# A change to a kernel

A Trainium2 kernel in Tile for eight cores. Each change is traced through the code before it is run; then its result is given, and at the end why.

## The inputs

From the reference program:

~~~python
kernel_name = 'mk_recurrent_d2_jaxref_r8_56ee85'
~~~

The reference program's inputs, by name, type and shape, before any split over the cores:

~~~text
L0_attn_x: bfloat16 [4, 1024, 128]
L0_attn_Wq: bfloat16 [128, 128]
L0_attn_Wk: bfloat16 [128, 128]
L0_attn_Wv: bfloat16 [128, 128]
L0_attn_Wproj: bfloat16 [128, 128]
L0_attn_lq1: bfloat16 [8]
L0_attn_lk1: bfloat16 [8]
L0_attn_lq2: bfloat16 [8]
L0_attn_lk2: bfloat16 [8]
L0_ffn_w_gate: bfloat16 [352, 128]
L0_ffn_w_up: bfloat16 [352, 128]
L0_ffn_w_down: bfloat16 [128, 352]
L1_attn_Wq: bfloat16 [128, 128]
L1_attn_Wk: bfloat16 [128, 128]
L1_attn_Wv: bfloat16 [128, 128]
L1_attn_Wo: bfloat16 [128, 128]
L1_attn_norm_const: bfloat16 [1, 16, 1, 1]
L1_ffn_wg: bfloat16 [8, 128]
L1_ffn_w1: bfloat16 [8, 256, 128]
L1_ffn_w3: bfloat16 [8, 256, 128]
L1_ffn_w2: bfloat16 [8, 128, 256]
~~~

## The kernel

This version passes the check below.

~~~python
import math
import numpy as np
import ml_dtypes
import concourse.bass as bass
from concourse import mybir
ACT = mybir.ActivationFunctionType
ALU = mybir.AluOpType
AX = mybir.AxisListType
F32 = mybir.dt.float32
F16 = mybir.dt.float16
BF = mybir.dt.bfloat16
I32 = mybir.dt.int32
LAMBDA_INIT = 0.8 - 0.6 * math.exp(-0.3 * 4)
RMS_EPS = float(np.finfo(np.float32).eps)
RSQRT_MAGIC = float(0x5F3759DF)
GRID_MAGIC = 1.5 * 2.0**22
ALL = ("core_a", "core_b", "hbm")
def input_shard_spec():
    return {
        "L0_attn_x": (("core_a", "core_b"), None, None),
        "L0_ffn_w_gate": (ALL, None),
        "L0_ffn_w_up": (ALL, None),
        "L0_ffn_w_down": (ALL, None),
        "L1_ffn_w1": (ALL, None, None),
        "L1_ffn_w3": (ALL, None, None),
        "L1_ffn_w2": (ALL, None, None),
    }
def _tables():
    inv_freq = 1.0 / 10000.0 ** (np.arange(0, 8, 2, dtype=np.float32) / 8)
    fr = np.outer(np.arange(1024, dtype=np.float32), inv_freq)
    cos, sin = np.cos(fr), np.sin(fr)
    dyn = np.zeros((2, 128, 12 * 128 + 128 + 64), np.float16)
    p = np.arange(128)
    for h in range(2):
        own = np.where(p < 64, 2 * p + h, 2 * (p - 64) + 1 - h)
        for j in range(4):
            for s in range(3):
                tok = (2 * j + s) * 128 + own if s < 2 else 2 * (128 * j + p) + h
                b = (3 * j + s) * 64
                dyn[h, :, b : b + 64] = np.tile(np.repeat(cos[tok], 4, axis=1), (1, 4))
                dyn[h, :, 768 + b : 832 + b] = np.tile(np.repeat(sin[tok], 4, axis=1), (1, 4))
        dyn[h, own, 1536 + p] = 1.0
        q = 2 * np.arange(64) + h
        dyn[h, :, 1664:1728] = np.where(own[:, None] <= q[None, :], 0.0, -30000.0)
    return dyn
def kernel(tc, ins, outs):
    nc = tc.nc
    V, S, T, P = nc.vector, nc.scalar, nc.tensor, nc.gpsimd
    I = ins
    out = outs[0]
    dyn_d = nc.inline_tensor(_tables(), name="dyn_tab")
    stat = np.zeros((128, 128 + 16 + 128), np.float32)
    stat[:, :128] = np.eye(128)
    pp_ = np.arange(128)
    for i in range(16):
        stat[:, 128 + i] = 4 * (pp_ // 32) + pp_ % 4 == i
    stat[:, 144:272] = (pp_[:, None] // 8 == pp_[None, :] // 8)
    stat_d = nc.inline_tensor(stat, name="stat_tab")
    eyes = np.concatenate([np.eye(128).astype(ml_dtypes.bfloat16).view(np.float16), np.eye(128).astype(np.float16)], axis=1)
    eyes_d = nc.inline_tensor(eyes, name="eye_tab")
    import contextlib
    with contextlib.ExitStack() as es:
        cp = es.enter_context(tc.sbuf_pool(name="const", bufs=1))
        wk = es.enter_context(tc.sbuf_pool(name="work", bufs=2))
        pts = es.enter_context(tc.sbuf_pool(name="pts", bufs=3))
        psS = es.enter_context(tc.psum_pool(name="psS", bufs=2))
        psO = es.enter_context(tc.psum_pool(name="psO", bufs=1))
        psM = es.enter_context(tc.psum_pool(name="psM", bufs=1))
        cnt = [0]
        def ct(shape, dt, name):
            return cp.tile(shape, dt, name=name)
        def wt(shape, dt, name, bufs=None):
            return wk.tile(shape, dt, name=name, tag=name, **({"bufs": bufs} if bufs else {}))
        def lane(tag):
            def alloc(shape, dt):
                cnt[0] += 1
                return psM.tile(shape, dt, name=f"{tag}{cnt[0]}", tag=tag)
            return alloc
        pa, pb, pc = lane("pa"), lane("pb"), lane("pc")
        def tt(E, out, a, b, op=ALU.mult):
            E.tensor_tensor(out=out, in0=a, in1=b, op=op)
        def ts(E, out, a, s1, op0, s2=None, op1=None):
            if op1 is None:
                E.tensor_scalar(out=out, in0=a, scalar1=s1, scalar2=None, op0=op0)
            else:
                E.tensor_scalar(out=out, in0=a, scalar1=s1, scalar2=s2, op0=op0, op1=op1)
        def stt(out, a, s, b, op0, op1, acc=None):
            V.scalar_tensor_tensor(out=out, in0=a, scalar=s, in1=b, op0=op0, op1=op1, accum_out=acc)
        def rsqrt(dst, x, n, iters=2, tag="rs"):
            y = wt([128, n], I32, tag + "y")
            a = wt([128, n], F32, tag + "a")
            ts(V, y[:], x.bitcast(I32), 1, ALU.logical_shift_right)
            ts(V, y[:], y[:], -1.0, ALU.mult, RSQRT_MAGIC, ALU.add)
            yf = y[:].bitcast(F32)
            for it in range(iters):
                tt(V, a[:], yf, yf)
                stt(a[:], a[:], -0.5, x, ALU.mult, ALU.mult)
                stt(dst if it == iters - 1 else yf, a[:], 1.5, yf, ALU.add, ALU.mult)
        x = I["L0_attn_x"]
        xk = ct([128, 8, 128], BF, "xk")
        xv = x[0].rearrange("(k p) c -> p k c", p=128)
        nc.sync.dma_start(out=xk[:, 0:2], in_=xv[:, 0:2])
        eyes_t = ct([128, 256], F16, "eyes")
        nc.scalar.dma_start(out=eyes_t[:], in_=eyes_d[:, :])
        idb = eyes_t[:, 0:128].bitcast(BF)
        idh = eyes_t[:, 128:256]
        wraw = {}
        def load(E, key, src, shape=(128, 128)):
            t = ct(list(shape), BF, "raw_" + key)
            E.dma_start(out=t[:], in_=src)
            wraw[key] = t
        for n in ("Wv", "Wk", "Wq"):
            load(nc.scalar, n, I["L0_attn_" + n][:, :])
        warm = ct([128, 1], F32, "warm")
        V.memset(warm[:], 0.0)
        S.activation(warm[:], warm[:], ACT.Exp)
        hS = nc.sync.snap(nc.sync.partition_id() & 1)
        dyn = ct([128, 1728], F16, "dyn")
        dv = dyn_d[bass.ds(hS, 1)].rearrange("o p f -> (o p) f")
        nc.sync.dma_start(out=dyn[:, 1536:], in_=dv[:, 1536:])
        nc.sync.dma_start(out=xk[:, 2:8], in_=xv[:, 2:8])
        nc.sync.dma_start(out=dyn[:, :1536], in_=dv[:, :1536])
        stt_t = ct([128, 272], F32, "stat")
        nc.sync.dma_start(out=stt_t[:], in_=stat_d[:, :])
        idf = stt_t[:, 0:128]
        mask16 = stt_t[:, 128:144]
        bdm = stt_t[:, 144:272]
        perm = dyn[:, 1536:1664]
        mbias = dyn[:, 1664:1728]
        fw = ct([128, 176], BF, "fw")
        P.memset(fw[:], 0.0)
        nc.sync.dma_start(out=fw[0:44, 0:128], in_=I["L0_ffn_w_gate"][:, :])
        nc.sync.dma_start(out=fw[44:88, 0:128], in_=I["L0_ffn_w_up"][:, :])
        nc.sync.dma_start(out=fw[88:120, :], in_=I["L0_ffn_w_down"].rearrange("r (f c) -> (r f) c", f=2))
        xq = ct([128, 4, 128], BF, "xq")
        nc.sync.dma_start(
            out=xq[:],
            in_=x[0].rearrange("(j p two) c -> two p j c", two=2, p=128)[bass.ds(hS, 1)].rearrange("o p j c -> (o p) j c"),
        )
        load(nc.sync, "Wproj", I["L0_attn_Wproj"][:, :])
        lamb = ct([128, 4, 8], BF, "lamb")
        for i, n in enumerate(("lq1", "lk1", "lq2", "lk2")):
            P.dma_start(out=lamb[:, i, :], in_=I["L0_attn_" + n][:].partition_broadcast(128))
        m1 = ct([128, 2, 128], BF, "m1")
        m3 = ct([128, 2, 128], BF, "m3")
        m2 = ct([128, 256], BF, "m2")
        nc.sync.dma_start(out=m1[:], in_=I["L1_ffn_w1"][0].rearrange("(c p) h -> p c h", p=128))
        nc.sync.dma_start(out=m3[:], in_=I["L1_ffn_w3"][0].rearrange("(c p) h -> p c h", p=128))
        nc.sync.dma_start(out=m2[:], in_=I["L1_ffn_w2"][0])
        for n in ("Wq", "Wk", "Wv", "Wo"):
            load(nc.sync, "1" + n, I["L1_attn_" + n][:, :])
        load(nc.sync, "wg", I["L1_ffn_wg"][:, :], (8, 128))
        ncst = ct([128, 1], BF, "ncst")
        nc.sync.dma_start(
            out=ncst[:],
            in_=I["L1_attn_norm_const"].rearrange("a h b c -> h (a b c)").unsqueeze(1).to_broadcast([16, 8, 1]),
        )
        def layernorm_stats(src, n, mu, rstd, tag):
            st = wt([128, n, 6], F32, tag + "st", 1)
            for k in range(n):
                V.bn_stats(out=st[:, k, :], in_=src(k))
            v2 = wt([128, n], F32, tag + "v", 1)
            if n <= 3:
                ag = wt([128, n, 2], F32, tag + "ag", 1)
                for k in range(n):
                    V.bn_aggr(out=ag[:, k, :], in_=st[:, k, :])
                V.tensor_copy(out=mu, in_=ag[:, :, 0])
                ts(V, v2[:], ag[:, :, 1], 1e-5, ALU.add)
            else:
                me, mo = st[:, :, 1], st[:, :, 4]
                d = wt([128, n], F32, tag + "d", 1)
                tt(V, mu, me, mo, ALU.add)
                ts(V, mu, mu, 0.5, ALU.mult)
                tt(V, d[:], me, mo, ALU.subtract)
                tt(V, v2[:], st[:, :, 2], st[:, :, 5], ALU.add)
                tt(V, d[:], d[:], d[:])
                ts(V, v2[:], v2[:], 1.0 / 128, ALU.mult, 1e-5, ALU.add)
                stt(v2[:], d[:], 0.25, v2[:], ALU.mult, ALU.add)
            rsqrt(rstd, v2[:], n, 2, tag + "r")
        xn = ct([128, 8, 128], F16, "xn")
        mu = ct([128, 8], F32, "mu")
        rs = ct([128, 8], F32, "rs")
        def ln_keys(lo, hi):
            layernorm_stats(lambda k: xk[:, lo + k, :], hi - lo, mu[:, lo:hi], rs[:, lo:hi], f"ln{lo}")
            for k in range(lo, hi):
                ts(V, xn[:, k, :], xk[:, k, :], mu[:, k : k + 1], ALU.subtract, rs[:, k : k + 1], ALU.mult)
        ln_keys(0, 2)
        wqkvT = ct([128, 3, 128], F16, "wqkvT")
        tv = pa([128, 128], BF)
        T.transpose(tv[:], wraw["Wv"][:], idb)
        tp = pb([128, 2, 128], BF)
        for i, n in enumerate(("Wq", "Wk")):
            T.transpose(tp[:, i, :], wraw[n][:], idb)
        for i in range(2):
            S.copy(wqkvT[:, i, :].rearrange("p (g d i) -> p g i d", d=8, i=4), tp[:, i, :].rearrange("p (g i d) -> p g i d", d=8, i=4))
        wm = wt([128, 8], F32, "wm")
        V.tensor_reduce(out=wm[:], in_=tv[:].rearrange("p (h e) -> p h e", e=16), axis=AX.X, op=ALU.add)
        ts(V, wm[:], wm[:], 1.0 / 16, ALU.mult)
        tt(V, wqkvT[:, 2, :].rearrange("p (h e) -> p h e", e=16), tv[:].rearrange("p (h e) -> p h e", e=16),
           wm[:].unsqueeze(2).to_broadcast([128, 8, 16]), ALU.subtract)
        lamv = ct([128, 8, 2], F32, "lamv")
        wprT = ct([128, 128], BF, "wprT")
        def prep_l0():
            lp = wt([128, 2, 8], F32, "lp")
            tt(V, lp[:], lamb[:].rearrange("p (a b) e -> p a b e", b=2)[:, :, 0, :], lamb[:].rearrange("p (a b) e -> p a b e", b=2)[:, :, 1, :])
            ls = wt([128, 2], F32, "ls")
            V.tensor_reduce(out=ls[:], in_=lp[:], axis=AX.X, op=ALU.add)
            S.activation(ls[:], ls[:], ACT.Exp)
            V.memset(lamv[:], 1.0)
            tt(V, ls[:, 0:1], ls[:, 1:2], ls[:, 0:1], ALU.subtract)
            ts(V, ls[:, 0:1], ls[:, 0:1], -LAMBDA_INIT, ALU.add)
            ts(V, lamv[:, :, 1], lamv[:, :, 1], ls[:, 0:1], ALU.mult)
            t = pb([128, 128], BF)
            T.transpose(t[:], wraw["Wproj"][:], idb)
            yield 0.6
            S.copy(wprT[:], t[:])
            yield 0.5
        xnT = ct([128, 8, 128], F16, "xnT")
        kT = ct([128, 8, 128], F16, "kT")
        qm = ct([128, 4, 16, 128], F16, "qm")
        vp = ct([128, 8, 8, 17], F16, "vp")
        P.memset(vp[:], 1.0)
        kready = [False] * 4
        vready = [False] * 4
        def chunk(j, pm):
            t = pm([128, 2, 128], F16)
            for k in range(2):
                T.transpose(t[:, k, :], xn[:, 2 * j + k, :], perm)
            yield 0.6
            S.copy(xnT[:, 2 * j : 2 * j + 2, :], t[:])
            yield 0.6
            qk_ps = pm([128, 3, 128], F32)
            for k in range(2):
                T.matmul(qk_ps[:, k, :], lhsT=xnT[:, 2 * j + k, :], rhs=wqkvT[:, 1, :], start=True, stop=True)
            for k in range(2):
                T.matmul(qk_ps[64 * k : 64 * k + 64, 2, :], lhsT=xnT[:, 2 * j + k, 0:64], rhs=wqkvT[:, 0, :], start=True, stop=True)
            yield 0.7
            qk = wt([128, 3, 128], F16, "qk")
            sq = wt([128, 3, 128], F32, "sq")
            S.activation(sq[:], qk_ps[:], ACT.Square)
            S.copy(qk[:], qk_ps[:])
            v_ps = pm([128, 2, 128], F32)
            for k in range(2):
                T.matmul(v_ps[:, k, :], lhsT=xnT[:, 2 * j + k, :], rhs=wqkvT[:, 2, :], start=True, stop=True)
            ss = wt([128, 3, 16], F32, "ss")
            V.tensor_reduce(out=ss[:], in_=sq[:].rearrange("p s (g d i) -> p (s g) i d", d=8, i=4), axis=AX.X, op=ALU.add)
            ts(V, ss[:], ss[:], 0.125, ALU.mult, RMS_EPS, ALU.add)
            rih = wt([128, 12, 4], F16, "rih")
            rsqrt(rih[:].rearrange("p a b -> p (a b)"), ss[:].rearrange("p s h -> p (s h)"), 48, 2, "rq")
            qg = qk[:].rearrange("p s (g d i) -> p (s g) d i", d=8, i=4)
            tt(V, qg, qg, rih[:].unsqueeze(2).to_broadcast([128, 12, 8, 4]))
            cosb = dyn[:, 192 * j : 192 * j + 192].rearrange("p (a c) -> p a c", c=16)
            sinb = dyn[:, 768 + 192 * j : 960 + 192 * j].rearrange("p (a c) -> p a c", c=16)
            qv = qk[:].rearrange("p s (g t c) -> p (s g) t c", t=2, c=16)
            ra = wt([128, 12, 2, 16], F16, "ra")
            rb = wt([128, 12, 2, 16], F16, "rb")
            tt(V, ra[:], qv, cosb.unsqueeze(2).to_broadcast([128, 12, 2, 16]))
            tt(V, rb[:, :, 0, :], qv[:, :, 1, :], sinb)
            tt(V, rb[:, :, 1, :], qv[:, :, 0, :], sinb)
            y = wt([128, 12, 2, 16], F16, "yr")
            tt(V, y[:, :, 0, :], ra[:, :, 0, :], rb[:, :, 0, :], ALU.add)
            tt(V, y[:, :, 1, :], ra[:, :, 1, :], rb[:, :, 1, :], ALU.subtract)
            yield 0.9
            S.copy(vp[:, 2 * j : 2 * j + 2, :, 0:16], v_ps[:].rearrange("p k (h e) -> p k h e", e=16))
            vready[j] = True
            yield 4.0
            t2 = pm([128, 3, 128], F16)
            for s in range(3):
                T.transpose(t2[:, s, :], y[:, 4 * s : 4 * s + 4].rearrange("p g t c -> p (g t c)"), idh)
            V.tensor_copy(out=kT[:, 2 * j : 2 * j + 2, :], in_=t2[:, 0:2, :])
            if j:
                qT = wt([128, 128], F16, "qT")
                V.tensor_copy(out=qT[:], in_=t2[:, 2, :])
            for a in range(2):
                tt(P if j > 1 or j + a == 2 else V, qm[:, j, 8 * a : 8 * a + 8], (qT[:] if j else t2[:, 2, :]).unsqueeze(1).to_broadcast([128, 8, 128]),
                   mask16[:, 8 * a : 8 * a + 8].unsqueeze(2).to_broadcast([128, 8, 128]))
            kready[j] = True
        onorm = {}
        def order(j):
            return [2 * j, 2 * j + 1] + list(range(2 * j))
        pts_of, o_of = {}, {}
        def scores(j, kb, hf):
            w = 64 if kb == 2 * j + 1 else 128
            if hf == 0:
                pts_of[j, kb] = pts.tile([128, 16, 128], F16, name=f"pt{j}_{kb}", tag="pt")
            pt = pts_of[j, kb]
            s = psS.tile([128, 2, 512], F32, name=f"s{j}_{kb}_{hf}", tag="s")
            for gg in range(2):
                g = 2 * hf + gg
                T.matmul(s[:, gg, 0 : 4 * w], lhsT=kT[:, kb, :], rhs=qm[:, j, 4 * g : 4 * g + 4, 128 - w : 128], start=True, stop=kb < 2 * j)
            if kb >= 2 * j:
                for gg in range(2):
                    T.matmul(s[:, gg, 0 : 4 * w].rearrange("p (i c) -> p i c", i=4)[:, :, 0:64], lhsT=idh,
                             rhs=mbias.unsqueeze(1).to_broadcast([128, 4, 64]), start=False, stop=True)
            S.activation(pt[:, 8 * hf : 8 * hf + 8, 0:w].rearrange("p (g i) c -> p g i c", g=2),
                         s[:, :, 0 : 4 * w].rearrange("p g (i c) -> p g i c", i=4), ACT.Exp, scale=1.0 / math.sqrt(8.0))
        def values(j, kb, hf):
            w = 64 if kb == 2 * j + 1 else 128
            first, last = kb == 2 * j, kb == order(j)[-1]
            if first and hf == 0:
                o_of[j] = psO.tile([128, 272], F32, name=f"o{j}", tag="o")
            o, pt = o_of[j], pts_of[j, kb]
            for sh in range(8 * hf, 8 * hf + 8):
                T.matmul(o[128 - w : 128, 17 * sh : 17 * sh + 17], lhsT=pt[:, sh, 0:w], rhs=vp[:, kb, sh // 2, :],
                         start=first and sh == 0, stop=last and sh == 15, skip_group_check=True)
            if last and hf == 1:
                with tc.high_priority():
                    o3 = o[:].rearrange("p (s e) -> p s e", e=17)
                    rl = wt([128, 16], F32, "rl")
                    V.reciprocal(rl[:], o3[:, :, 16])
                    tt(V, rl[:], rl[:], lamv[:].rearrange("p a b -> p (a b)"))
                    on = wt([128, 16, 16], F32, "on", 4)
                    tt(V, on[:], o3[:, :, 0:16], rl[:].unsqueeze(2).to_broadcast([128, 16, 16]))
                    onorm[j] = on
        def quant(xin, n, dst, floor, tag, shrink=None, E=None):
            nb = n // 16
            mx = wt([128, nb], F32, tag + "mx")
            V.tensor_reduce(out=mx[:], in_=xin.rearrange("p (b e) -> p b e", e=16), axis=AX.X, op=ALU.max, apply_absolute_value=True)
            ts(V, mx[:], mx[:], 1.0 / 6.0, ALU.mult, floor, ALU.max)
            E = E or P
            rc = wt([128, nb], F32, tag + "rc")
            if shrink:
                ts(V, rc[:], mx[:], shrink, ALU.mult)
                V.reciprocal(rc[:], rc[:])
            else:
                V.reciprocal(rc[:], mx[:])
            v = wt([128, n], F32, tag + "v")
            c = wt([128, n], F32, tag + "c")
            b3 = lambda a: a.rearrange("p (b e) -> p b e", e=16)
            bc = lambda a: a.unsqueeze(2).to_broadcast([128, nb, 16])
            tt(E, b3(v[:]), b3(xin), bc(rc[:]))
            yield 2.0
            ts(V, c[:].bitcast(I32), v[:].bitcast(I32), 0x7F800000, ALU.bitwise_and)
            ts(V, c[:], c[:], 1.0, ALU.max, GRID_MAGIC, ALU.mult)
            tt(E, v[:], v[:], c[:], ALU.add)
            tt(E, v[:], v[:], c[:], ALU.subtract)
            tt(E, b3(dst), b3(v[:]), bc(mx[:]))
            yield 5.0
            yield 0.5
        g4 = ct([128, 4, 128], F32, "g4")
        qready = [False]
        muq = ct([128, 4], F32, "muq")
        rsq = ct([128, 4], F32, "rsq")
        def ffn_in():
            layernorm_stats(lambda k: xq[:, k, :], 4, muq[:], rsq[:], "lq")
            yield 2.0
            qready[0] = True
        gready = [False] * 4
        wdn = ct([128, 4, 128], F16, "wdn")
        def ffn(j, pf):
            while not qready[0]:
                yield
            xnq = wt([128, 128], F32, "xnq")
            ts(V, xnq[:], xq[:, j, :], muq[:, j : j + 1], ALU.subtract, rsq[:, j : j + 1], ALU.mult)
            xqq = wt([128, 128], F32, "xqq")
            yield from quant(xnq[:], 128, xqq[:], 1e-12, "qx", E=V)
            tx = pf([128, 128], F32)
            T.transpose(tx[:], xqq[:], idf)
            yield 0.6
            xqT = wt([128, 128], F32, "xqT")
            S.copy(xqT[:], tx[:])
            yield 0.6
            th = wt([128, 352], F32, "th")
            for a in range(2):
                gu = pf([128, 2, 176], F32)
                for w in range(2):
                    if w:
                        yield 0.5
                    T.matmul(gu[:, w, :], lhsT=xqT[:], rhs=fev[:, 4 * a : 4 * a + 4, 44 * w : 44 * w + 44], start=True, stop=True)
                yield 0.9
                ta = th[:, 176 * a : 176 * a + 176]
                S.activation(ta, gu[:, 0, :], ACT.Tanh, scale=0.5)
                stt(ta, ta, 1.0, gu[:, 0, :], ALU.add, ALU.mult)
                tt(V, ta, ta, gu[:, 1, :])
                yield 1.2
            hq = wt([128, 352], F16, "hq")
            yield from quant(th[:], 352, hq[:], 2e-12, "qh")
            ht = pf([128, 4, 128], F16)
            parts = [(n, c0, f) for f in range(2) for n, c0 in ((128, 0), (48, 128))]
            for q, (n, c0, f) in enumerate(parts):
                T.transpose(ht[0:n, q, :], hq[:, 176 * f + c0 : 176 * f + c0 + n], idh)
            yield 0.8
            hT = wt([128, 4, 128], F16, "hT")
            for n, k in ((128, 0), (48, 1)):
                S.copy(hT[0:n].rearrange("p (f k) c -> p f k c", k=2)[:, :, k], ht[0:n].rearrange("p (f k) c -> p f k c", k=2)[:, :, k])
            yield 0.8
            yp = pf([128, 128], F32)
            for q, (n, c0, f) in enumerate(parts):
                T.matmul(yp[:], lhsT=hT[0:n, q, :], rhs=wdn[0:n, q, :], start=q == 0, stop=q == 3)
            yield 0.8
            ty = wt([128, 128], F32, "ty")
            S.activation(ty[:], yp[:], ACT.Tanh, scale=0.25)
            stt(g4[:, j, :], ty[:], 1.0, yp[:], ALU.add, ALU.mult)
            gready[j] = True
            yield 0.5
        x1 = ct([128, 4, 128], F32, "x1")
        def finish0(j, pm):
            while j not in onorm:
                yield
            E = V if j == 3 else P
            on = onorm[j]
            od = wt([128, 8, 16], F32, "od")
            ov = on[:].rearrange("p (a b) e -> p a b e", b=2)
            tt(E, od[:], ov[:, :, 0, :], ov[:, :, 1, :], ALU.add)
            sq = wt([128, 8, 16], F32, "osq")
            tt(E, sq[:], od[:], od[:])
            yield 0.0
            var = wt([128, 8], F32, "ovar")
            V.tensor_reduce(out=var[:], in_=sq[:], axis=AX.X, op=ALU.add)
            ts(V, var[:], var[:], 1.0 / 16, ALU.mult, 1e-5, ALU.add)
            rv = wt([128, 8], F32, "orv")
            rsqrt(rv[:], var[:], 8, 2, "ro")
            oh = wt([128, 8, 16], F16, "oh")
            tt(E, oh[:], od[:], rv[:].unsqueeze(2).to_broadcast([128, 8, 16]))
            yield 4.0
            yield 0.1
            tp = pm([128, 128], F16)
            T.transpose(tp[:], oh[:].rearrange("p a e -> p (a e)"), idh)
            yield 0.6
            oT = wt([128, 128], F16, "oT")
            S.copy(oT[:], tp[:])
            yield 0.6
            while not gready[j]:
                yield
            sp = pm([128, 128], F32)
            T.matmul(sp[:], lhsT=oT[:], rhs=wprT[:], start=True, stop=True)
            sg = wt([128, 128], F32, "sg")
            stt(sg[:], sp[:], 0.25 * (1.0 - LAMBDA_INIT), g4[:, j, :], ALU.mult, ALU.mult)
            tt(E, x1[:, j, :], sg[:], xq[:, j, :], ALU.add)
            yield 1.5
        w1T = ct([128, 384], BF, "w1T")
        woTs = ct([128, 128], F16, "woTs")
        wgT = ct([128, 8], BF, "wgT")
        vsc = ct([128, 1], F32, "vsc")
        l1ready = [False]
        def prep_l1():
            t = pb([128, 4, 128], BF)
            for i, n in enumerate(("1Wq", "1Wk", "1Wv", "1Wo")):
                T.transpose(t[:, i, :], wraw[n][:], idb)
            yield
            S.copy(w1T[:].rearrange("p (a b) -> p a b", a=3), t[:, 0:3, :])
            S.activation(vsc[:], ncst[:], ACT.Tanh, scale=0.5)
            yield
            ts(V, vsc[:], vsc[:], 1.0, ALU.add, -0.5 * math.log(1024.0), ALU.mult)
            S.activation(vsc[:], vsc[:], ACT.Exp)
            ts(V, woTs[:], t[:, 3, :], vsc[:], ALU.mult)
            yield
            t2 = pb([128, 8], BF)
            T.transpose(t2[:], wraw["wg"][:], idb[0:8, 0:8])
            yield
            S.copy(wgT[:], t2[:])
            l1ready[0] = True
            yield
        qnT = ct([128, 4, 128], F16, "qnT")
        kn = ct([128, 4, 2, 128], F16, "kn")
        v1 = ct([128, 4, 128], F16, "v1")
        xT1 = ct([128, 512], F16, "xT1")
        xw = ct([128, 8, 384], F16, "xw")
        wdr = nc.dram_tensor("wdr", [384, 8], F16)
        wbc = ct([128, 3, 128, 8], F16, "wbc")
        ews = {}
        def layer1(j, pm):
            while not l1ready[0]:
                yield
            mu1 = wt([128, 1], F32, "mu1")
            rs1 = wt([128, 1], F32, "rs1")
            layernorm_stats(lambda k: x1[:, j, :], 1, mu1[:], rs1[:], "l1")
            xn1 = wt([128, 128], F16, "xn1")
            ts(V, xn1[:], x1[:, j, :], mu1[:], ALU.subtract, rs1[:], ALU.mult)
            yield 3.0
            yield 0.3
            tp = pm([128, 128], F16)
            T.transpose(tp[:], xn1[:], idh)
            yield 0.6
            xT = xT1[:, 128 * j : 128 * j + 128]
            S.copy(xT, tp[:])
            yield 0.6
            lg = pm([128, 8], F32)
            T.matmul(lg[:], lhsT=xT, rhs=wgT[:], start=True, stop=True)
            yield 0.6
            l = wt([128, 8], F32, "lg")
            V.tensor_copy(out=l[:], in_=lg[:])
            m8 = wt([128, 8], F32, "m8")
            V.max(out=m8[:], in_=l[:])
            df = wt([128, 1], F32, "df")
            tt(V, df[:], m8[:, 0:1], m8[:, 1:2], ALU.subtract)
            yield 0.8
            th = wt([128, 1], F32, "thr")
            S.activation(th[:], df[:], ACT.Tanh, scale=0.5)
            wa = wt([128, 2], F32, "wa")
            ts(V, wa[:, 0:1], th[:], 0.5, ALU.mult, 0.5, ALU.add)
            ts(V, wa[:, 1:2], th[:], -0.5, ALU.mult, 0.5, ALU.add)
            e1 = wt([128, 8], F32, "e1")
            ew = wt([128, 8], F32 if j == 3 else F16, f"ew{j == 3}")
            ews[j] = ew
            ts(V, e1[:], l[:], m8[:, 0:1], ALU.is_equal, wa[:, 0:1], ALU.mult)
            ts(V, l[:], l[:], m8[:, 1:2], ALU.is_equal, wa[:, 1:2], ALU.mult)
            tt(V, ew[:], e1[:], l[:], ALU.add)
            if j < 3:
                nc.sync.dma_start(out=wdr[128 * j : 128 * j + 128, :], in_=ew[:])
                nc.sync.dma_start(out=wbc[:, j], in_=wdr[128 * j : 128 * j + 128, :].partition_broadcast(128))
            yield 0.5
            qkv = pm([128, 3, 128], F32)
            T.matmul(qkv[:], lhsT=xT, rhs=w1T[:, 0:384].rearrange("p (a b) -> p a b", a=3), start=True, stop=True)
            yield 0.7
            sq = wt([128, 2, 128], F32, "sq1")
            S.activation(sq[:], qkv[:, 0:2, :], ACT.Square)
            S.copy(v1[:, j, :], qkv[:, 2, :])
            ss = wt([128, 2, 16], F32, "ss1")
            V.tensor_reduce(out=ss[:], in_=sq[:].rearrange("p s (h d) -> p s h d", d=8), axis=AX.X, op=ALU.add)
            ts(V, ss[:], ss[:], 1e-24, ALU.max)
            ri = wt([128, 32], F32, "ri1")
            rsqrt(ri[:], ss[:].rearrange("p s h -> p (s h)"), 32, 2, "r1")
            yield 3.0
            tt(V, kn[:, j].rearrange("p s (h d) -> p (s h) d", d=8), qkv[:, 0:2, :].rearrange("p s (h d) -> p (s h) d", d=8),
               ri[:].unsqueeze(2).to_broadcast([128, 32, 8]))
            yield 0.7
            tq = pm([128, 128], F16)
            T.transpose(tq[:], kn[:, j, 0, :], idh)
            yield 0.5
            S.copy(qnT[:, j, :], tq[:])
            yield 0.6
            if j < 3:
                tt(P, xw[:, :, 128 * j : 128 * j + 128], xT.unsqueeze(1).to_broadcast([128, 8, 128]), wbc[:, j].rearrange("p t e -> p e t"))
            yield 0.6
        def moe3(y):
            n = 384
            for e in range(8):
                for cc in range(2):
                    h = psS.tile([128, 2, 512], F32, name=f"h{e}_{cc}", tag="s")
                    T.matmul(h[:, 0, 0:n], lhsT=mev[:, e, 128 * cc : 128 * cc + 128], rhs=xT1[:, 0:n], start=True, stop=True)
                    T.matmul(h[:, 1, 0:n], lhsT=mev[:, e, 256 + 128 * cc : 384 + 128 * cc], rhs=xw[:, e, 0:n], start=True, stop=True)
                    sl = wt([128, n], BF, "sl", 3)
                    S.activation(sl[:], h[:, 0, 0:n], ACT.Silu)
                    a = wt([128, n], BF, "a", 3)
                    tt(V, a[:], sl[:], h[:, 1, 0:n])
                    for k in range(3):
                        T.matmul(y[:, 128 * k : 128 * k + 128], lhsT=a[:, 128 * k : 128 * k + 128],
                                 rhs=mev[:, e, 512 + 128 * cc : 640 + 128 * cc],
                                 start=e == 0 and cc == 0 and k == 0, stop=e == 7 and cc == 1 and k == 2, skip_group_check=True)
                    yield
        def moe1(ew, acc):
            for ep in range(4):
                h = psS.tile([128, 2, 512], F32, name=f"h3_{ep}", tag="s")
                y = pa([128, 2, 128], F32) if ep % 2 else psO.tile([128, 2, 128], F32, name=f"y3_{ep}", tag="o")
                for q in range(4):
                    e, cc = 2 * ep + q // 2, q % 2
                    T.matmul(h[:, 0, 128 * q : 128 * q + 128], lhsT=mev[:, e, 128 * cc : 128 * cc + 128], rhs=xT1[:, 384:512], start=True, stop=True)
                    T.matmul(h[:, 1, 128 * q : 128 * q + 128], lhsT=mev[:, e, 256 + 128 * cc : 384 + 128 * cc], rhs=xT1[:, 384:512], start=True, stop=True)
                sl = wt([128, 512], BF, "sl3")
                S.activation(sl[:], h[:, 0, :], ACT.Silu)
                a = wt([128, 512], BF, "a3")
                tt(V, a[:], sl[:], h[:, 1, :])
                for q in range(4):
                    e, cc = 2 * ep + q // 2, q % 2
                    T.matmul(y[:, q // 2, :], lhsT=a[:, 128 * q : 128 * q + 128], rhs=mev[:, e, 512 + 128 * cc : 640 + 128 * cc],
                             start=cc == 0, stop=cc == 1)
                for k in range(2):
                    e = 2 * ep + k
                    if e == 0:
                        ts(V, acc, y[:, k, :], ew[:, e : e + 1], ALU.mult)
                    else:
                        stt(acc, y[:, k, :], ew[:, e : e + 1], acc, ALU.mult, ALU.add)
                yield
        fmine = ct([128, 152], F32, "fmine")
        mmine = ct([128, 768], BF, "mmine")
        def prep_ffn_weights():
            wq = ct([128, 176], F32, "fwq")
            yield from quant(fw[:], 176, wq[:], 1e-12, "qw", shrink=1.0 + 2.0**-16, E=V)
            tp = pb([128, 2, 128], F32)
            P.memset(fmine[:], 0.0)
            T.transpose(tp[:, 0, 0:120], wq[0:120, 0:128], idf[0:120, 0:120])
            T.transpose(tp[0:48, 1, 0:120], wq[0:120, 128:176], idf[0:120, 0:120])
            yield 0.9
            V.tensor_copy(out=fmine[:, 0:120], in_=tp[:, 0, 0:120])
            V.tensor_copy(out=fmine[0:48, 120:152], in_=tp[0:48, 1, 88:120])
            gather(fev[:], fmine[:], "R p f -> S p R f")
            for n, o0, k in ((128, 88, 0), (48, 120, 1)):
                V.tensor_copy(out=wdn[0:n].rearrange("p (f k) (r w) -> p k r w f", k=2, r=8)[:, k],
                              in_=fev[0:n, :, o0 : o0 + 32].rearrange("p r (w f) -> p r w f", f=2))
            yield
        def prep_moe_weights():
            src = [m1[:, 0, :], m1[:, 1, :], m3[:, 0, :], m3[:, 1, :], m2[:, 0:128], m2[:, 128:256]]
            for blk in range(2):
                t = pb([128, 3, 128], BF)
                for i in range(3):
                    T.transpose(t[:, i, :], src[3 * blk + i], idb)
                yield
                S.copy(mmine[:, 384 * blk : 384 * blk + 384].rearrange("p (a b) -> p a b", a=3), t[:])
            gather(mev[:], mmine[:], "R p f -> S p R f")
            yield
        RG = [list(range(8))]
        fev = ct([128, 8, 152], F32, "fev")
        mev = ct([128, 8, 768], BF, "mev")
        def gather(dst, src, pattern):
            with tc.collective(replica_groups=RG, shared_outs=[dst], sems=1) as cc:
                (recv,) = cc.sems
                n = cc.remote_dma_broadcast_einops(dst, src, remote_sem=recv, repeat=pattern)
                cc.wait_inc(recv, 16, acquire=[dst])
        def run(*gens):
            for g in gens:
                for _ in g:
                    pass
        def mix(main, fillers, per=1):
            f = (s_ for g in fillers for s_ in g)
            for _ in main:
                for _ in range(per):
                    next(f, None)
            for _ in f:
                pass
        kvm = ct([128, 128], F16, "kvm")
        kev = ct([128, 8, 128], F16, "kev")
        def chain(*gens):
            for g in gens:
                yield from g
        def until(g, cond):
            while not cond():
                next(g)
        def ln_rest():
            ln_keys(2, 4)
            ln_keys(4, 8)
            yield
        def together(*gens):
            live = list(gens)
            while live:
                for g in list(live):
                    if next(g, live) is live:
                        live.remove(g)
        pending = []
        def attend(j):
            for kb in order(j):
                for hf in range(2):
                    scores(j, kb, hf)
                    pending.append((j, kb, hf))
                    if len(pending) > 2:
                        values(*pending.pop(0))
                    yield
            if j == 3:
                for u in pending:
                    values(*u)
        run(chunk(0, pa))
        run(ln_rest())
        together(attend(0), chain(prep_l0(), chunk(1, pa)), chain(prep_moe_weights(), prep_l1()), chain(ffn_in(), prep_ffn_weights()))
        a1 = attend(1)
        next(a1), next(a1)
        together(chain(chunk(2, pa), chunk(3, pa)), chain(ffn(0, pb), ffn(1, pb)), a1)
        a2 = attend(2)
        next(a2), next(a2)
        together(chain(finish0(0, pc), layer1(0, pc)), ffn(2, pa), ffn(3, pb), a2)
        a3 = attend(3)
        next(a3), next(a3)
        together(chain(finish0(1, pc), layer1(1, pc)), chain(finish0(2, pb), layer1(2, pb)))
        run(a3)
        def last():
            yield from finish0(3, pc)
            yield from layer1(3, pc)
            kvp = pc([128, 128], F32)
            for j in range(4):
                T.matmul(kvp[:], lhsT=v1[:, j, :], rhs=kn[:, j, 1, :], start=j == 0, stop=j == 3)
            tt(V, kvm[:], kvp[:], bdm)
            gather(kev[:], kvm[:], "R p f -> S p R f")
            yield
        ya = psO.tile([128, 384], F32, name="ya", tag="o")
        yb = ct([128, 128], F32, "yb")
        def urgent(g):
            while True:
                with tc.high_priority():
                    if next(g, g) is g:
                        return
                yield
        mix(urgent(last()), [moe3(ya)], 1)
        gg1 = ct([128, 4, 128], F32, "gg1")
        S.activation(gg1[:, 0:3, :], ya[:].rearrange("p (k c) -> p k c", k=3), ACT.Silu)
        run(moe1(ews[3], yb[:]))
        S.activation(gg1[:, 3, :], yb[:], ACT.Silu)
        b2 = V.snap(V.partition_id() & 6)
        kvs = ct([128, 128], F16, "kvs")
        kpair = kev[:, bass.ds(b2, 2), :]
        tt(V, kvs[:], kpair[:, 0, :], kpair[:, 1, :], ALU.add)
        mp = pb([128, 128], F32)
        T.matmul(mp[:], lhsT=kvs[:], rhs=woTs[:], start=True, stop=True)
        M = ct([128, 128], F16, "M")
        V.tensor_copy(out=M[:], in_=mp[:])
        for hh in range(2):
            sp = (pb, pc)[hh]([128, 2, 128], F32)
            for k in range(2):
                T.matmul(sp[:, k, :], lhsT=qnT[:, 2 * hh + k, :], rhs=M[:], start=True, stop=True)
            fo = ct([128, 2, 128], F32, f"fo{hh}")
            tt(V, fo[:], sp[:], gg1[:, 2 * hh : 2 * hh + 2, :])
            ob = ct([128, 2, 128], BF, f"ob{hh}")
            tt(V, ob[:], fo[:], x1[:, 2 * hh : 2 * hh + 2, :], ALU.add)
            oe = ct([128, 2, 8, 128], BF, f"oe{hh}")
            gather(oe[:], ob[:], "R p j c -> S p j R c")
            for k in range(2):
                (nc.sync if k else nc.scalar).dma_start(
                    out=out.rearrange("b (j p h) c -> p j b (h c)", p=128, h=2)[:, 2 * hh + k],
                    in_=oe[:, k].rearrange("p (b h) c -> p b (h c)", h=2))
~~~

## The check

Each version is built for the chip and then run in the instruction-level simulator with its race detector on. The run must end, and the outputs must be finite and agree with the reference within bounds. A version can fail by a data race, a semaphore race, a deadlock, NaN or inf, wrong values, a read of memory that it has not written, or a refusal by the build. The simulator fills memory that was never written with NaN and refuses most reads of bytes that still belong to an earlier tile. Tile gives a tile its slot at its first write; tiles of one tag take their slots in the order in which the code first writes them, while other ready work may be reordered; a deadlock over slots is found when the kernel is built.

## Change 1, to the kernel above

~~~diff
--- before.py
+++ after.py
@@ -61,7 +61,7 @@
     import contextlib
     with contextlib.ExitStack() as es:
         cp = es.enter_context(tc.sbuf_pool(name="const", bufs=1))
-        wk = es.enter_context(tc.sbuf_pool(name="work", bufs=2))
+        wk = es.enter_context(tc.sbuf_pool(name="work", bufs=3))
         pts = es.enter_context(tc.sbuf_pool(name="pts", bufs=3))
         psS = es.enter_context(tc.psum_pool(name="psS", bufs=2))
         psO = es.enter_context(tc.psum_pool(name="psO", bufs=1))
@@ -71,12 +71,17 @@
             return cp.tile(shape, dt, name=name)
         def wt(shape, dt, name, bufs=None):
             return wk.tile(shape, dt, name=name, tag=name, **({"bufs": bufs} if bufs else {}))
-        def lane(tag):
-            def alloc(shape, dt):
+        banks = ["pa", "pb", "pc"]
+        class Bank:
+            tag = None
+            def __call__(self, shape, dt):
+                self.tag = self.tag or banks.pop(0)
                 cnt[0] += 1
-                return psM.tile(shape, dt, name=f"{tag}{cnt[0]}", tag=tag)
-            return alloc
-        pa, pb, pc = lane("pa"), lane("pb"), lane("pc")
+                return psM.tile(shape, dt, name=f"{self.tag}{cnt[0]}", tag=self.tag)
+            def free(self):
+                if self.tag:
+                    banks.append(self.tag)
+                self.tag = None
         def tt(E, out, a, b, op=ALU.mult):
             E.tensor_tensor(out=out, in0=a, in1=b, op=op)
         def ts(E, out, a, s1, op0, s2=None, op1=None):
@@ -186,9 +191,10 @@
                 ts(V, xn[:, k, :], xk[:, k, :], mu[:, k : k + 1], ALU.subtract, rs[:, k : k + 1], ALU.mult)
         ln_keys(0, 2)
         wqkvT = ct([128, 3, 128], F16, "wqkvT")
-        tv = pa([128, 128], BF)
+        ba, bb = Bank(), Bank()
+        tv = ba([128, 128], BF)
         T.transpose(tv[:], wraw["Wv"][:], idb)
-        tp = pb([128, 2, 128], BF)
+        tp = bb([128, 2, 128], BF)
         for i, n in enumerate(("Wq", "Wk")):
             T.transpose(tp[:, i, :], wraw[n][:], idb)
         for i in range(2):
@@ -198,9 +204,10 @@
         ts(V, wm[:], wm[:], 1.0 / 16, ALU.mult)
         tt(V, wqkvT[:, 2, :].rearrange("p (h e) -> p h e", e=16), tv[:].rearrange("p (h e) -> p h e", e=16),
            wm[:].unsqueeze(2).to_broadcast([128, 8, 16]), ALU.subtract)
+        ba.free(), bb.free()
         lamv = ct([128, 8, 2], F32, "lamv")
         wprT = ct([128, 128], BF, "wprT")
-        def prep_l0():
+        def prep_l0(pm):
             lp = wt([128, 2, 8], F32, "lp")
             tt(V, lp[:], lamb[:].rearrange("p (a b) e -> p a b e", b=2)[:, :, 0, :], lamb[:].rearrange("p (a b) e -> p a b e", b=2)[:, :, 1, :])
             ls = wt([128, 2], F32, "ls")
@@ -210,10 +217,11 @@
             tt(V, ls[:, 0:1], ls[:, 1:2], ls[:, 0:1], ALU.subtract)
             ts(V, ls[:, 0:1], ls[:, 0:1], -LAMBDA_INIT, ALU.add)
             ts(V, lamv[:, :, 1], lamv[:, :, 1], ls[:, 0:1], ALU.mult)
-            t = pb([128, 128], BF)
+            t = pm([128, 128], BF)
             T.transpose(t[:], wraw["Wproj"][:], idb)
             yield 0.6
             S.copy(wprT[:], t[:])
+            pm.free()
             yield 0.5
         xnT = ct([128, 8, 128], F16, "xnT")
         kT = ct([128, 8, 128], F16, "kT")
@@ -228,6 +236,7 @@
                 T.transpose(t[:, k, :], xn[:, 2 * j + k, :], perm)
             yield 0.6
             S.copy(xnT[:, 2 * j : 2 * j + 2, :], t[:])
+            pm.free()
             yield 0.6
             qk_ps = pm([128, 3, 128], F32)
             for k in range(2):
@@ -263,6 +272,7 @@
             yield 0.9
             S.copy(vp[:, 2 * j : 2 * j + 2, :, 0:16], v_ps[:].rearrange("p k (h e) -> p k h e", e=16))
             vready[j] = True
+            pm.free()
             yield 4.0
             t2 = pm([128, 3, 128], F16)
             for s in range(3):
@@ -274,6 +284,7 @@
             for a in range(2):
                 tt(P if j > 1 or j + a == 2 else V, qm[:, j, 8 * a : 8 * a + 8], (qT[:] if j else t2[:, 2, :]).unsqueeze(1).to_broadcast([128, 8, 128]),
                    mask16[:, 8 * a : 8 * a + 8].unsqueeze(2).to_broadcast([128, 8, 128]))
+            pm.free()
             kready[j] = True
         onorm = {}
         def order(j):
@@ -359,6 +370,7 @@
             yield 0.6
             xqT = wt([128, 128], F32, "xqT")
             S.copy(xqT[:], tx[:])
+            pf.free()
             yield 0.6
             th = wt([128, 352], F32, "th")
             for a in range(2):
@@ -372,6 +384,7 @@
                 S.activation(ta, gu[:, 0, :], ACT.Tanh, scale=0.5)
                 stt(ta, ta, 1.0, gu[:, 0, :], ALU.add, ALU.mult)
                 tt(V, ta, ta, gu[:, 1, :])
+                pf.free()
                 yield 1.2
             hq = wt([128, 352], F16, "hq")
             yield from quant(th[:], 352, hq[:], 2e-12, "qh")
@@ -383,6 +396,7 @@
             hT = wt([128, 4, 128], F16, "hT")
             for n, k in ((128, 0), (48, 1)):
                 S.copy(hT[0:n].rearrange("p (f k) c -> p f k c", k=2)[:, :, k], ht[0:n].rearrange("p (f k) c -> p f k c", k=2)[:, :, k])
+            pf.free()
             yield 0.8
             yp = pf([128, 128], F32)
             for q, (n, c0, f) in enumerate(parts):
@@ -391,6 +405,7 @@
             ty = wt([128, 128], F32, "ty")
             S.activation(ty[:], yp[:], ACT.Tanh, scale=0.25)
             stt(g4[:, j, :], ty[:], 1.0, yp[:], ALU.add, ALU.mult)
+            pf.free()
             gready[j] = True
             yield 0.5
         x1 = ct([128, 4, 128], F32, "x1")
@@ -419,12 +434,15 @@
             yield 0.6
             oT = wt([128, 128], F16, "oT")
             S.copy(oT[:], tp[:])
+            pm.free()
             yield 0.6
             while not gready[j]:
                 yield
             sp = pm([128, 128], F32)
             T.matmul(sp[:], lhsT=oT[:], rhs=wprT[:], start=True, stop=True)
+            yield 0.6
             sg = wt([128, 128], F32, "sg")
+            pm.free()
             stt(sg[:], sp[:], 0.25 * (1.0 - LAMBDA_INIT), g4[:, j, :], ALU.mult, ALU.mult)
             tt(E, x1[:, j, :], sg[:], xq[:, j, :], ALU.add)
             yield 1.5
@@ -433,8 +451,8 @@
         wgT = ct([128, 8], BF, "wgT")
         vsc = ct([128, 1], F32, "vsc")
         l1ready = [False]
-        def prep_l1():
-            t = pb([128, 4, 128], BF)
+        def prep_l1(pm):
+            t = pm([128, 4, 128], BF)
             for i, n in enumerate(("1Wq", "1Wk", "1Wv", "1Wo")):
                 T.transpose(t[:, i, :], wraw[n][:], idb)
             yield
@@ -444,11 +462,13 @@
             ts(V, vsc[:], vsc[:], 1.0, ALU.add, -0.5 * math.log(1024.0), ALU.mult)
             S.activation(vsc[:], vsc[:], ACT.Exp)
             ts(V, woTs[:], t[:, 3, :], vsc[:], ALU.mult)
-            yield
-            t2 = pb([128, 8], BF)
+            pm.free()
+            yield
+            t2 = pm([128, 8], BF)
             T.transpose(t2[:], wraw["wg"][:], idb[0:8, 0:8])
             yield
             S.copy(wgT[:], t2[:])
+            pm.free()
             l1ready[0] = True
             yield
         qnT = ct([128, 4, 128], F16, "qnT")
@@ -474,12 +494,14 @@
             yield 0.6
             xT = xT1[:, 128 * j : 128 * j + 128]
             S.copy(xT, tp[:])
+            pm.free()
             yield 0.6
             lg = pm([128, 8], F32)
             T.matmul(lg[:], lhsT=xT, rhs=wgT[:], start=True, stop=True)
             yield 0.6
             l = wt([128, 8], F32, "lg")
             V.tensor_copy(out=l[:], in_=lg[:])
+            pm.free()
             m8 = wt([128, 8], F32, "m8")
             V.max(out=m8[:], in_=l[:])
             df = wt([128, 1], F32, "df")
@@ -514,11 +536,13 @@
             yield 3.0
             tt(V, kn[:, j].rearrange("p s (h d) -> p (s h) d", d=8), qkv[:, 0:2, :].rearrange("p s (h d) -> p (s h) d", d=8),
                ri[:].unsqueeze(2).to_broadcast([128, 32, 8]))
+            pm.free()
             yield 0.7
             tq = pm([128, 128], F16)
             T.transpose(tq[:], kn[:, j, 0, :], idh)
             yield 0.5
             S.copy(qnT[:, j, :], tq[:])
+            pm.free()
             yield 0.6
             if j < 3:
                 tt(P, xw[:, :, 128 * j : 128 * j + 128], xT.unsqueeze(1).to_broadcast([128, 8, 128]), wbc[:, j].rearrange("p t e -> p e t"))
@@ -539,17 +563,18 @@
                                  rhs=mev[:, e, 512 + 128 * cc : 640 + 128 * cc],
                                  start=e == 0 and cc == 0 and k == 0, stop=e == 7 and cc == 1 and k == 2, skip_group_check=True)
                     yield
+        ybank = Bank()
         def moe1(ew, acc):
             for ep in range(4):
                 h = psS.tile([128, 2, 512], F32, name=f"h3_{ep}", tag="s")
-                y = pa([128, 2, 128], F32) if ep % 2 else psO.tile([128, 2, 128], F32, name=f"y3_{ep}", tag="o")
+                y = ybank([128, 2, 128], F32) if ep % 2 else psO.tile([128, 2, 128], F32, name=f"y3_{ep}", tag="o")
                 for q in range(4):
                     e, cc = 2 * ep + q // 2, q % 2
                     T.matmul(h[:, 0, 128 * q : 128 * q + 128], lhsT=mev[:, e, 128 * cc : 128 * cc + 128], rhs=xT1[:, 384:512], start=True, stop=True)
                     T.matmul(h[:, 1, 128 * q : 128 * q + 128], lhsT=mev[:, e, 256 + 128 * cc : 384 + 128 * cc], rhs=xT1[:, 384:512], start=True, stop=True)
-                sl = wt([128, 512], BF, "sl3")
+                sl = wt([128, 512], BF, "sl3", 2)
                 S.activation(sl[:], h[:, 0, :], ACT.Silu)
-                a = wt([128, 512], BF, "a3")
+                a = wt([128, 512], BF, "a3", 2)
                 tt(V, a[:], sl[:], h[:, 1, :])
                 for q in range(4):
                     e, cc = 2 * ep + q // 2, q % 2
@@ -564,29 +589,31 @@
                 yield
         fmine = ct([128, 152], F32, "fmine")
         mmine = ct([128, 768], BF, "mmine")
-        def prep_ffn_weights():
+        def prep_ffn_weights(pm):
             wq = ct([128, 176], F32, "fwq")
             yield from quant(fw[:], 176, wq[:], 1e-12, "qw", shrink=1.0 + 2.0**-16, E=V)
-            tp = pb([128, 2, 128], F32)
+            tp = pm([128, 2, 128], F32)
             P.memset(fmine[:], 0.0)
             T.transpose(tp[:, 0, 0:120], wq[0:120, 0:128], idf[0:120, 0:120])
             T.transpose(tp[0:48, 1, 0:120], wq[0:120, 128:176], idf[0:120, 0:120])
             yield 0.9
             V.tensor_copy(out=fmine[:, 0:120], in_=tp[:, 0, 0:120])
             V.tensor_copy(out=fmine[0:48, 120:152], in_=tp[0:48, 1, 88:120])
+            pm.free()
             gather(fev[:], fmine[:], "R p f -> S p R f")
             for n, o0, k in ((128, 88, 0), (48, 120, 1)):
                 V.tensor_copy(out=wdn[0:n].rearrange("p (f k) (r w) -> p k r w f", k=2, r=8)[:, k],
                               in_=fev[0:n, :, o0 : o0 + 32].rearrange("p r (w f) -> p r w f", f=2))
             yield
-        def prep_moe_weights():
+        def prep_moe_weights(pm):
             src = [m1[:, 0, :], m1[:, 1, :], m3[:, 0, :], m3[:, 1, :], m2[:, 0:128], m2[:, 128:256]]
             for blk in range(2):
-                t = pb([128, 3, 128], BF)
+                t = pm([128, 3, 128], BF)
                 for i in range(3):
                     T.transpose(t[:, i, :], src[3 * blk + i], idb)
                 yield
                 S.copy(mmine[:, 384 * blk : 384 * blk + 384].rearrange("p (a b) -> p a b", a=3), t[:])
+                pm.free()
             gather(mev[:], mmine[:], "R p f -> S p R f")
             yield
         RG = [list(range(8))]
@@ -626,38 +653,55 @@
                 for g in list(live):
                     if next(g, live) is live:
                         live.remove(g)
-        pending = []
-        def attend(j):
-            for kb in order(j):
-                for hf in range(2):
-                    scores(j, kb, hf)
-                    pending.append((j, kb, hf))
-                    if len(pending) > 2:
-                        values(*pending.pop(0))
-                    yield
-            if j == 3:
-                for u in pending:
-                    values(*u)
-        run(chunk(0, pa))
+        class Lane:
+            def __init__(self, *fns):
+                self.bank = Bank()
+                self.g = chain(*(f(*a, self.bank) for f, *a in fns))
+                self.at, self.live = 0.0, True
+            def step(self, now):
+                if self.live and now >= self.at and (self.bank.tag or banks):
+                    d = next(self.g, self)
+                    self.live = d is not self
+                    self.at = now + (STEP if d is None or d is self else d)
+                    return True
+                return False
+        STEP = 1.2
+        PERSLOT = 3
+        bank = Bank()
+        run(chunk(0, bank))
         run(ln_rest())
-        together(attend(0), chain(prep_l0(), chunk(1, pa)), chain(prep_moe_weights(), prep_l1()), chain(ffn_in(), prep_ffn_weights()))
-        a1 = attend(1)
-        next(a1), next(a1)
-        together(chain(chunk(2, pa), chunk(3, pa)), chain(ffn(0, pb), ffn(1, pb)), a1)
-        a2 = attend(2)
-        next(a2), next(a2)
-        together(chain(finish0(0, pc), layer1(0, pc)), ffn(2, pa), ffn(3, pb), a2)
-        a3 = attend(3)
-        next(a3), next(a3)
-        together(chain(finish0(1, pc), layer1(1, pc)), chain(finish0(2, pb), layer1(2, pb)))
-        run(a3)
+        together(chain(prep_l0(bank), chunk(1, bank)), chain(*(f(b) for b in [Bank()] for f in (prep_moe_weights, prep_l1))),
+                 chain(ffn_in(), prep_ffn_weights(Bank())))
+        units = [(j, kb, hf) for j in range(4) for kb in order(j) for hf in range(2)]
+        chunks = Lane((chunk, 2), (chunk, 3))
+        lanes = [chunks] + [Lane((finish0, j), (layer1, j)) for j in range(3)] + [Lane((ffn, 0), (ffn, 2)), Lane((ffn, 1), (ffn, 3))]
+        now = 0.0
+        with tc.manual_schedule(engines={mybir.EngineType.PE}):
+            for u, (j, kb, hf) in enumerate(units):
+                while not kready[j]:
+                    now += STEP
+                    chunks.step(now)
+                scores(j, kb, hf)
+                if u >= 2:
+                    values(*units[u - 2])
+                now += STEP
+                n = 0
+                for l in lanes:
+                    n += n < PERSLOT and l.step(now)
+            for u in units[-2:]:
+                values(*u)
+            while any(l.live for l in lanes):
+                now += STEP / 2
+                for l in lanes:
+                    l.step(now)
         def last():
-            yield from finish0(3, pc)
-            yield from layer1(3, pc)
-            kvp = pc([128, 128], F32)
+            yield from finish0(3, bank)
+            yield from layer1(3, bank)
+            kvp = bank([128, 128], F32)
             for j in range(4):
                 T.matmul(kvp[:], lhsT=v1[:, j, :], rhs=kn[:, j, 1, :], start=j == 0, stop=j == 3)
             tt(V, kvm[:], kvp[:], bdm)
+            bank.free()
             gather(kev[:], kvm[:], "R p f -> S p R f")
             yield
         ya = psO.tile([128, 384], F32, name="ya", tag="o")
@@ -673,16 +717,17 @@
         S.activation(gg1[:, 0:3, :], ya[:].rearrange("p (k c) -> p k c", k=3), ACT.Silu)
         run(moe1(ews[3], yb[:]))
         S.activation(gg1[:, 3, :], yb[:], ACT.Silu)
+        mbank = Bank()
         b2 = V.snap(V.partition_id() & 6)
         kvs = ct([128, 128], F16, "kvs")
         kpair = kev[:, bass.ds(b2, 2), :]
         tt(V, kvs[:], kpair[:, 0, :], kpair[:, 1, :], ALU.add)
-        mp = pb([128, 128], F32)
+        mp = mbank([128, 128], F32)
         T.matmul(mp[:], lhsT=kvs[:], rhs=woTs[:], start=True, stop=True)
         M = ct([128, 128], F16, "M")
         V.tensor_copy(out=M[:], in_=mp[:])
         for hh in range(2):
-            sp = (pb, pc)[hh]([128, 2, 128], F32)
+            sp = (mbank, bank)[hh]([128, 2, 128], F32)
             for k in range(2):
                 T.matmul(sp[:, k, :], lhsT=qnT[:, 2 * hh + k, :], rhs=M[:], start=True, stop=True)
             fo = ct([128, 2, 128], F32, f"fo{hh}")
~~~

### Trace

1. The hunks, in order.
- The pool `work` goes from bufs=2 to 3.
- `lane` becomes class `Bank`, which takes a tag of "pa", "pb", "pc" from the list `banks` and returns it in `free`.
- `ba`, `bb` serve `tv`, `tp`.
- `prep_l0`, `prep_l1`, `prep_ffn_weights` and `prep_moe_weights` gain a `pm`.
- `free` calls enter `chunk`, `ffn`, `finish0` and `layer1`; in `finish0` one stands before the `stt` that reads `sp`, after a new `yield 0.6`.
- `moe1` takes `ybank`, and sets `sl3`, `a3` to 2 bufs.
- `attend` and its `together` calls become a loop over `units` with `Lane` objects, under `tc.manual_schedule(engines={mybir.EngineType.PE})`.
- `last` uses `bank`; the tail uses `mbank` and `bank`.

2. Space. Constants: `qm` 16384, `mev` 12288, `oe` 8192, `xw` and `wbc` 6144 each, `fev` 4864, and the rest come to about 98 KB. `pts` is 3 x 4096 = 12288. One set of default work tags is near 21.5 KB (`sq` 1536, `qhv`, `qhc` and `th` 1408 each, `sq1` 1024, `hT` 1024, and so on), so three are about 65 KB. `on`, `sl`, `a`, `sl3` and `a3` add about 13 KB. The total is near 188 KB against the roughly 208 KiB that the Trainium skill's SBUF page gives as usable. It fits, with well over 5 KiB to spare. PSUM stays at 2 x 2 banks (`s`) + 1 (`o`) + 3 = 8.

3. Can `banks.pop(0)` meet an empty list? `ba` and `bb` return theirs. `run(chunk(0, bank))` ends with `pm.free()`. The `together` call uses exactly three Banks: `bank`, the moe/l1 one, and the ffn-weights one. Every path in it ends freed. In `Lane.step` the guard is `(self.bank.tag or banks)`. Between two yields a lane allocates again only after its own `free` or with its tag kept, so one free bank is enough. At the tail `ybank`, `mbank` and `bank` hold one each: three in all.

4. Does any `free` come before a read of that bank is traced? `chunk` frees after `S.copy(xnT...)`, after the `vp` copy (the reads of `qk_ps` precede `v_ps` in the code, same tag), and after the `kT`, `qT` and `qm` lines. `ffn` frees after `tt(V, ta, ta, gu[:, 1, :])`, after both `hT` copies, and after the `stt` on `yp`. `layer1` frees `qkv` after the `kn` product. The suspicious one is `pm.free()` ahead of `stt(sg[:], sp[:], ...)`. `free` only appends a string; no yield lies between it and the `stt`, so no other lane can create a tile of that tag first. The read is traced before the next holder's first write, and the tile's release covers it.

5. Can the loop `while not kready[j]` spin for ever? It steps only `chunks`, which could be refused a bank. Units: 4 + 8 + 12 + 16 = 40; j=2 begins at u=12, j=3 at u=24. `chunks` is first in `lanes`. At u=0, now=1.2, it runs its first part; u=1..4 run parts 2 to 5, ending in `yield 4.0` with at=10.0. At u=8, now=10.8, it sets `kready[2]` and starts chunk 3. Parts 2 to 5 follow at u=9..12, and u=16 sets `kready[3]`. Bank contenders by then: `finish0(0)` waits for `onorm[0]`, set by `values(*units[3])` at u=5, and takes a bank near u=11; the ffn lanes have only reached `quant` steps, which hold none. Both flags are set before they are needed, so the loop is not entered.

6. Starvation under `PERSLOT = 3`. Three waiting finish lanes each return True from a bare `yield`, using up the slot, so the ffn lanes mostly do not run in the unit loop. Example: u=5 steps fin0, fin1, fin2 and nothing else; u=7 reaches `ffn(0)`. That delays `gready`, and fin0 then waits on it, having freed its bank. Does it end? The closing `while any(l.live for l in lanes)` has no `PERSLOT`, so ffn advances there. Waiters hold no bank, and holders always pass the guard. Tracing terminates; the effect is lost overlap.

7. Slots in code order, with PE fixed to that order. `pt`: at unit u the values run for u-2, so at most two tiles are still needed out of 3. `s`: `scores` and its `Exp` are adjacent, two slots. `o`: the first `values` of j+1 follows the last of j, whose `reciprocal` and product are traced right there. Work tags: three finish/layer1 lanes hold at most one tile each of `od`, `oh`, `xn1`, `lg`, `sq1`, against 3 slots; two ffn lanes hold one each of `th`, `hq`, `qhv`. `on` has 4 for j=0..3. The 1-buffer tags in `layernorm_stats` contain no yield. Each reused slot has all its accessors earlier in the code, so code order is itself a feasible schedule for PE and no cycle closes.

8. Reads against writes in trace order. `scores(0)` and `scores(1)` follow chunks 0 and 1. `lamv` is written in `prep_l0`, before any `values`. `fev`, `wdn`, `w1T`, `wgT` and `woTs` are written in `together`, before the lanes. `xw` reads `wbc[:, j]` after its own lane's DMA. `finish0(3)` finds `onorm[3]` from the drained units and `gready[3]` from the drained ffn lanes. `g4` is written before `gready`. `kvp` reads all `v1` and `kn`, finished by lane drain or by `layer1(3)`.

9. Engines and names. No GpSimd operand moves to PSUM: the P form of `qm` still uses `qT`. `STEP`, `banks`, `chain` and `kready` exist before they are called. No collective falls inside the manual region. The definition of `tc.manual_schedule` is not printed; nothing printed contradicts its call.

10. Accumulation. In `values` the only `start` is at sh=0 of kb=2j with w=128, which covers all four quadrants of the bank. That bank belongs to tag `o` alone, so other lanes' `start=True` cannot clear its bits. The order kb=2j, 2j+1, 0.. is kept by `units`.

11. Weighing. No fault followed from any step. The riskiest access is the read of `sp` after `pm.free()`, closed by the absence of a yield before `stt(sg[:], sp[:], ...)`; next is the fixed PE order, closed by the slot counts of step 7. Residual doubt is the unprinted scheduling context. The forecast is a pass.

Verdict before the run: it passes the check (chance of passing: 82 in 100).

### Result

The version passed the check.

## Why change 1 passed

A near version deadlocked:

~~~text
concourse.bass_interp.DeadlockException: Deadlock detected!
Tile xqq_1368 (needed by I-1432, InstTensorTensor from kernel.py::86) is waiting for a slot of tag 'xqq' (without tag= or offset=, a tile's tag is its name) of pool 'work' (bufs=2); all of that tag's slots are held by xqq_1307, xqq_873.
Tile oT_1114 (needed by I-1115, InstTensorCopy from kernel.py::436) is waiting for a slot of tag 'oT' (without tag= or offset=, a tile's tag is its name) of pool 'work' (bufs=2); all of that tag's slots are held by oT_761, oT_922.
Tile pb31_1251 (needed by I-1252, InstMatmult from kernel.py::369) is waiting for a slot of tag 'pb' of pool 'psM' (bufs=1); all of that tag's slots are held by pb28_1099.
[cut]
~~~

From that version to this one:

~~~diff
--- before.py
+++ after.py
@@ -62,5 +62,5 @@
     with contextlib.ExitStack() as es:
         cp = es.enter_context(tc.sbuf_pool(name="const", bufs=1))
-        wk = es.enter_context(tc.sbuf_pool(name="work", bufs=2))
+        wk = es.enter_context(tc.sbuf_pool(name="work", bufs=3))
         pts = es.enter_context(tc.sbuf_pool(name="pts", bufs=3))
         psS = es.enter_context(tc.psum_pool(name="psS", bufs=2))
@@ -573,7 +573,7 @@
                     T.matmul(h[:, 0, 128 * q : 128 * q + 128], lhsT=mev[:, e, 128 * cc : 128 * cc + 128], rhs=xT1[:, 384:512], start=True, stop=True)
                     T.matmul(h[:, 1, 128 * q : 128 * q + 128], lhsT=mev[:, e, 256 + 128 * cc : 384 + 128 * cc], rhs=xT1[:, 384:512], start=True, stop=True)
-                sl = wt([128, 512], BF, "sl3")
+                sl = wt([128, 512], BF, "sl3", 2)
                 S.activation(sl[:], h[:, 0, :], ACT.Silu)
-                a = wt([128, 512], BF, "a3")
+                a = wt([128, 512], BF, "a3", 2)
                 tt(V, a[:], sl[:], h[:, 1, :])
                 for q in range(4):
~~~

The easiest place to break is a work slot held across a wait. Each `finish0` lane writes `oT` with `S.copy(oT[:], tp[:])`, then idles at `while not gready[j]`; the only reader, `T.matmul(sp[:], lhsT=oT[:], ...)`, comes later. Three finish lanes run beside the ffn lanes that set `gready`, and `PERSLOT` slows those, so three `oT` tiles can be live at once. PE is held to code order, so that reader cannot move ahead of earlier PE work. `sbuf_pool(name="work", bufs=3)` gives each lane a slot.

With `bufs=2` the message shows `oT_1114` waiting while `oT_761` and `oT_922` hold both slots. Likely `pb28_1099` is the third lane's `tp`, whose copy needs `oT_1114`. Then `pb31_1251` waits for that bank. By the hunk headers its line 369 is `T.transpose(tx[:], xqq[:], idf)` of an ffn lane, and it likely stands in PE order ahead of the matmul that would free `oT_761`, which is traced only after `gready` is set. The `xqq_1368` wait is likely part of the same jam; the list is cut.

The rule comes from the message and the settled slot rule: a tile gets a slot at its first write and keeps it until its accesses end. The `2` on `sl3` and `a3` only keeps their old count.

The trace in hindsight. The forecast was right. Step 7 decided it: three finish/layer1 lanes, one tile each per tag, against 3 slots, with code order as a feasible schedule. Its lists omit `oT` and `xqq`, the two work tags in the message, but the counts cover them. Step 6 saw the wait on `gready` and that the bank was free, yet did not note that `oT` stays held there. Recounts agree: 40 units, j=2 at u=12, `kready[2]` at u=8, `kready[3]` at u=16, fin0's bank at u=11, 8 PSUM banks. Step 11 ranked the `sp` read above the slot risk that actually failed nearby. Step 9 rested on the unprinted `tc.manual_schedule`; the pass settles that doubt for this check, and nothing for the chip.

To carry over. When lanes are interleaved with one engine fixed to code order, count for each tag the tiles live across every wait loop, such as `oT` across `while not gready[j]`, and compare with `bufs`: three lanes that each hold a tile there need three slots if work that waits for the third tile, or for the bank its copy would free, stands in that order ahead of the readers that would free the other two.
